# Alternating the up-projection PSUM bank between two banks in the expert body loop, with later product waits on the tensor engine

A Trainium2 kernel in raw Bass, reviewed for correctness before it was run.

## The reference

~~~python
import numpy as np
import jax
import jax.numpy as jnp
def _softmax(x, axis=-1):
    return jax.nn.softmax(x, axis=axis)
def _gelu(x):
    return jax.nn.gelu(x, approximate=True)
def _silu(x):
    return jax.nn.silu(x)
def _sigmoid(x):
    return jax.nn.sigmoid(x)
def _layernorm(x, axis=-1, eps=1e-05):
    m = jnp.mean(x, axis=axis, keepdims=True)
    v = jnp.var(x, axis=axis, keepdims=True)
    return (x - m) / jnp.sqrt(v + eps)
def _scatter_add(tgt, idx, src, axis=0):
    return tgt.at[idx].add(src)
def _segment_sum(src, seg, n):
    return jax.ops.segment_sum(src, seg, n)
kernel_name = 'mk_flamingo_gated_d1_seqx_r4_f5b802'
def setup_inputs(seed: int=0):
    np.random.seed(seed)
    _w = jnp.asarray
    def _rec_inputs():
        import jax
        import jax.numpy as jnp
        _rk = jax.random.key(seed)
        x = 0.5 + 0.2887 * jax.random.normal(jax.random.fold_in(_rk, 1), (4, 512, 512), jnp.float32)
        _lenS = 512 - jax.random.randint(jax.random.fold_in(_rk, 7), (4,), 0, max(1, 512 // 4) + 1, jnp.int32)
        _lenS2 = 512 - jax.random.randint(jax.random.fold_in(_rk, 8), (4,), 0, max(1, 512 // 4) + 1, jnp.int32)
        _ctx_512P = jax.random.normal(jax.random.fold_in(_rk, 11), (4, 16, 128), jnp.float32)
        _ctx_512c = jax.random.dirichlet(jax.random.fold_in(_rk, 511), 0.3 * jnp.ones((16,), jnp.float32), (4, 512))
        _ctx_512t = jnp.einsum('bsk,bkd->bsd', _ctx_512c, _ctx_512P)
        _ctx_512t = _ctx_512t * jax.lax.rsqrt(jnp.mean(jnp.square(_ctx_512t)) + 1e-12) * 0.953939
        ctx_512 = -0.000392918 + 0.999932 * (_ctx_512t + 0.3 * jax.random.normal(jax.random.fold_in(_rk, 611), (4, 512, 128), jnp.float32))
        _g = jax.random.normal(jax.random.fold_in(_rk, 9001), (2, 1), jnp.float32)
        _g = jnp.sign(_g) * jnp.maximum(jnp.abs(_g), 1.0) + (_g == 0) * 1.0
        g_xattn = _g[0]
        g_ffn = _g[1]
        return (x, ctx_512, g_xattn, g_ffn)
    x, ctx_512, g_xattn, g_ffn = _rec_inputs()
    def _L0_xattn_setup():
        import jax, jax.numpy as jnp
        import numpy as np
        B, N, D = (16, 512, 128)
        H = 4
        TOP_K_RATIO = 0.3
        key = jax.random.key(seed)
        k1, k2, k3, k4 = jax.random.split(key, 4)
        h = jax.random.normal(k1, (B, N, D), dtype=jnp.float32)
        adj_raw = jax.random.uniform(k2, (B, N, N), dtype=jnp.float32)
        lim = 1.0 / np.sqrt(D)
        Wq = jax.random.uniform(k3, (D, D), minval=-lim, maxval=lim, dtype=jnp.float32)
        Wk = jax.random.uniform(k4, (D, D), minval=-lim, maxval=lim, dtype=jnp.float32)
        gamma_raw = jnp.float32(-0.85)
        return {'h': h, 'adj_raw': adj_raw, 'Wq': Wq, 'Wk': Wk, 'gamma_raw': gamma_raw}
    _L0_xattn_all = _L0_xattn_setup()
    _L0_xattn_in = {k: v for k, v in _L0_xattn_all.items() if k in ('Wq', 'Wk', 'gamma_raw')}
    del _L0_xattn_all
    def _L0_ffn_setup():
        import jax, jax.numpy as jnp
        import numpy as np
        NUM_ACT = 2
        key = jax.random.key(seed)
        k1, k2, k3, k4, k5 = jax.random.split(key, 5)
        B, S, D, I, E = (4, 128, 512, 1024, 8)
        x = jax.random.normal(k1, (B, S, D), dtype=jnp.float32)
        gate_w = jax.random.normal(k2, (E, D), dtype=jnp.float32) * 0.02
        w1 = jax.random.normal(k3, (E, I, D), dtype=jnp.float32) * 0.02
        w2 = jax.random.normal(k4, (E, D, I), dtype=jnp.float32) * 0.02
        w3 = jax.random.normal(k5, (E, I, D), dtype=jnp.float32) * 0.02
        return {'x': x, 'gate_w': gate_w, 'w1': w1, 'w2': w2, 'w3': w3}
    _L0_ffn_all = _L0_ffn_setup()
    _L0_ffn_in = {k: v for k, v in _L0_ffn_all.items() if k in ('gate_w', 'w1', 'w2', 'w3')}
    del _L0_ffn_all
    return {'x': x, 'ctx_512': ctx_512, 'g_xattn': g_xattn, 'g_ffn': g_ffn, 'L0_xattn_Wq': _L0_xattn_in['Wq'], 'L0_xattn_Wk': _L0_xattn_in['Wk'], 'L0_xattn_gamma_raw': _L0_xattn_in['gamma_raw'], 'L0_ffn_gate_w': _L0_ffn_in['gate_w'], 'L0_ffn_w1': _L0_ffn_in['w1'], 'L0_ffn_w2': _L0_ffn_in['w2'], 'L0_ffn_w3': _L0_ffn_in['w3']}
def reference(x, ctx_512, g_xattn, g_ffn, L0_xattn_Wq, L0_xattn_Wk, L0_xattn_gamma_raw, L0_ffn_gate_w, L0_ffn_w1, L0_ffn_w2, L0_ffn_w3):
    import jax
    import jax.numpy as jnp
    def _L0_xattn_ref(h, adj_raw, Wq, Wk, gamma_raw):
        import jax, jax.numpy as jnp
        import numpy as np
        B, N, D = (16, 512, 128)
        H = 4
        TOP_K_RATIO = 0.3
        b, n, dm = h.shape
        d = dm // H
        Q = (h @ Wq.T).reshape(b, n, H, d).transpose(0, 2, 1, 3)
        K = (h @ Wk.T).reshape(b, n, H, d).transpose(0, 2, 1, 3)
        sim = jnp.einsum('bhnd,bhmd->bnm', Q, K) / (jnp.sqrt(jnp.float32(d)) * H)
        k = max(1, int(n * TOP_K_RATIO))
        topk_vals = jax.lax.top_k(sim, k)[0]
        threshold = topk_vals[:, :, -1:]
        sparse_mask = (sim >= threshold).astype(sim.dtype)
        A_learned = jax.nn.sigmoid(sim) * sparse_mask
        A_learned = (A_learned + jnp.swapaxes(A_learned, -1, -2)) * 0.5
        gamma = jax.nn.sigmoid(gamma_raw)
        return (1.0 - gamma) * adj_raw + gamma * A_learned
    def _L0_ffn_ref(x, gate_w, w1, w2, w3):
        import jax, jax.numpy as jnp
        import numpy as np
        NUM_ACT = 2
        B, S, D = x.shape
        xt = x.reshape(-1, D)
        scores = jnp.einsum('ti,ei->te', xt, gate_w)
        probs = jax.nn.softmax(scores, axis=-1)
        expert_weights, expert_indices = jax.lax.top_k(probs, NUM_ACT)
        expert_weights = expert_weights / expert_weights.sum(axis=-1, keepdims=True)
        x1 = jax.nn.silu(jnp.einsum('ti,eoi->teo', xt, w1))
        x3 = jnp.einsum('ti,eoi->teo', xt, w3)
        expert_outs_all = jnp.einsum('teo,eio->tei', x1 * x3, w2)
        sel = jnp.take_along_axis(expert_outs_all, expert_indices[:, :, None], axis=1)
        out = jnp.einsum('tai,ta->ti', sel, expert_weights)
        return out.reshape(B, S, D)
    x = x + jnp.tanh(g_xattn[0]) * _L0_xattn_ref(ctx_512, _layernorm(x, axis=-1), L0_xattn_Wq, L0_xattn_Wk, L0_xattn_gamma_raw)
    x = x + jnp.tanh(g_ffn[0]) * _L0_ffn_ref(_layernorm(x, axis=-1), L0_ffn_gate_w, L0_ffn_w1, L0_ffn_w2, L0_ffn_w3)
    return x
_drawn_inputs = setup_inputs
def setup_inputs(seed=0):
    import zlib
    import numpy as np
    out = dict(_drawn_inputs(seed))
    spreads = {}
    factors = {}
    for name, (base, spread) in spreads.items():
        noise = np.random.default_rng([zlib.crc32(name.encode()), seed]).standard_normal(out[name].shape)
        drawn = base * np.exp(spread * noise) if base else spread * noise
        out[name] = jnp.asarray(drawn.astype(out[name].dtype))
    for name, factor in factors.items():
        out[name] = (out[name] * factor).astype(out[name].dtype)
    return out
~~~

## The kernel before

This version passed the check below.

Parts that the change does not touch are left out, as marked.

~~~python
from contextlib import ExitStack
import concourse.bass as bass
from concourse import mybir
F32 = mybir.dt.float32
F32R = mybir.dt.float32r
BF16 = mybir.dt.bfloat16
F16 = mybir.dt.float16
I8 = mybir.dt.int8
I32 = mybir.dt.int32
U32 = mybir.dt.uint32
ALU = mybir.AluOpType
ACT = mybir.ActivationFunctionType
AX = mybir.AxisListType
P = 128
B, N, D = 4, 512, 512
TOKENS = B * N
TB = N // P
TILES = B * TB
HALF = TILES // 2
KTH = int(N * 0.3)
SIM_SCALE = 1.0 / (32.0 ** 0.5 * 4.0)
EPS = 1e-5
E, I = 8, 1024
DC = D // P
IC = I // P
COLS = 512
PAIR = 2 * TB
PICKS = 2 * PAIR
EARLY, WRITTEN = 1, 2
PER = TOKENS // P + 2 * EARLY
PLACES = E * PER
REGION = PER * P
META, TOKEN, SCALE, SHIFT = D, D + E, D + E + 1, D + E + 2
ROW = D + E + 3
GROUPS, OPS, OPW = 3, 4, 1024
SEARCH = 4
ON_VECTOR = 3
WINDOW = 8
AIM = KTH - (WINDOW + 1) / 2
NEWTON = 180.5
BIG = 3.0e38
WORK_END = 2064
SCRATCH = TB * N + 2 * N
WARM = 10
EVERY = 2
SIGNED = range(EVERY - 1, TILES, EVERY)
FLAGGED = [t for t in range(TILES) if t not in SIGNED]
RING = 6
AHEAD = 5
HUGE = float(2 ** 100)
PAIR_COLS = 2 * P
WIDE_COLS = PAIR_COLS + P // 2
PAIR_TILES = ((0, P), (P, P))
WIDE_TILES = PAIR_TILES + ((PAIR_COLS, P // 2),)
MOST = 2 * TOKENS // P
BODY_ROWS = 3 * (PER // 2)
NEVER = float(MOST)
FIRST, END, PAIR_TURN, WIDE_AT, THIRD_AT, WIDE_TURN, FRESH_AT, WIDE_SO_FAR, WIDE_IN_ALL = range(9)
ENTRIES, ENTRY_ROW = 9, 12
def build(nc, x, xT, ctxT, wq_rows, wk_rows, gateT, weights, gains, out):
    found = nc.dram_tensor("found", (P + TOKENS + 2 * P, ROW), F32).ap()
# ... lines 62 to 69 left out
    with stack:
        def sb(name, shape, dt=F32, on=stack):
            return on.enter_context(nc.sbuf_tensor(name, shape, dt))
        def sem(name):
            return stack.enter_context(nc.semaphore(name))
# ... lines 75 to 94 left out
        S = front[:, 0:TILES * N].rearrange("p (t n) -> p t n", n=N)
# ... lines 96 to 182 left out
        xT_lo = sb("xT_lo", [P, DC, P], F32R)
        act_g = sb("act_g", [P, 2, COLS])
        h = sb("h", [P, 2, COLS])
        hT_hi = sb("hT_hi", [P, 2, COLS], F32R)
# ... lines 187 to 193 left out
        y_body = sb("y_body", [P, 2, D])
        xT_body_hi = sb("xT_body_hi", [P, DC, WIDE_COLS], F32R)
        xT_body_lo = sb("xT_body_lo", [P, DC, WIDE_COLS], F32R)
        ctx_sb = work[:, 0:2048].rearrange("p (b n) -> p b n", b=B)
        base_score = wk[:, :].rearrange("p (t e) -> p t e", e=E)
        wqk = scratch[:, 0:P]
        ones = scratch[:, P:2 * P]
        sim_stats = scratch[:, 2 * P:2 * P + 6 * TILES].rearrange("p (b i s) -> p b i s", b=B, s=6)
        pads = scratch[:, 512:512 + 3 * ROW].rearrange("p (j n) -> p j n", j=3)
        pad = pads[:, 0, :]
        xT_in_raw = [raw[:, 1 + k // 2, DC * N * (k % 2):DC * N * (k % 2 + 1)].rearrange("p (c n) -> p c n", c=DC) for k in range(B)]
        QT = [work[:, 2048 + N * k:2048 + N * (k + 1)] for k in range(B)]
        flags = [work[:, 4096 + 256 * k:4352 + 256 * k].bitcast(BF16) for k in range(ON_VECTOR)]
        signs = [work[:, 4864 + 128 * k:4992 + 128 * k].bitcast(I8) for k in range(2 * (HALF - ON_VECTOR))]
        over = [work[:, 4096 + 256 * k:4352 + 256 * k].bitcast(BF16) for k in range(HALF)]
        over += [raw[:, 2, 256 * k:256 * (k + 1)].bitcast(BF16) for k in range(HALF)]
        squares_x = raw[:, 2, TILES * P:TILES * P + TB * N].rearrange("p (i n) -> p i n", n=N)
        left_over = work[:, 4096:4096 + N]
        A_at = [scratch[:, 0:2048], work[:, 2048:4096], work[:, 0:2048], work[:, 2048:4096]]
        A = [at.rearrange("p (i n) -> p i n", i=TB) for at in A_at]
        routing = [scratch, xb[:, 2:4, :, :].rearrange("p b i n -> p (b i n)")]
        SLOTS = PICKS * P // 2
        in_slot = [r[:, 0:SLOTS].bitcast(F16).rearrange("p (m s) -> p m s", s=P) for r in routing]
        in_column = [r[:, SLOTS:SLOTS + PICKS * PLACES // 2].bitcast(F16).rearrange("p (m c) -> p m c", m=PICKS) for r in routing]
        early_hot = [in_slot[k][:, 0:PAIR, :] for k in (0, 0, 1)]
        squares = [scratch[:, 0:TB * N].rearrange("p (i n) -> p i n", n=N), A[2]]
        turned = [scratch[0:E, TB * N + N * k:TB * N + N * (k + 1)] for k in range(2)] + [S[0:E, 3 * TB + k, :] for k in range(2)]
        table_f = scratch[:, SCRATCH - ENTRIES * E:SCRATCH]
        over_half_f, odd_f, wide, over_half, odd = (scratch[:, SCRATCH - (ENTRIES + k) * E:SCRATCH - (ENTRIES + k - 1) * E] for k in range(1, 6))
        over_half, odd = over_half.bitcast(I32), odd.bitcast(I32)
        body_rows = scratch[:, TB * N:TB * N + E * BODY_ROWS]
        row_shift = scratch[:, TB * N + E * BODY_ROWS:TB * N + E * BODY_ROWS + 3 * PLACES].rearrange("p (j c) -> p j c", j=3)
        by_chunk = [[w[:, :, :].rearrange("p k (c w m) -> p k c w m", c=DC, w=2) for w in ws] for ws in (w_hi[0:2], w_lo[0:2])]
        by_rows = [w[:, :, :].rearrange("p k (c n) -> p k c n", c=DC) for w in (*w_hi[0:2], *w_lo[0:2])]
        raw_by_rows = [raw[:, q, :].rearrange("p (k c n) -> p k c n", k=OPS, c=DC) for q in range(2)]
        h_chunk_hi = hT_hi[:, :, :].rearrange("p s n -> p (s n)")
        h_chunk_lo = hT_lo[:, :, :].rearrange("p s n -> p (s n)")
        y_tiles = [y[:, :], y_body[:, 0, :], y_body[:, 1, :]]
        token_i = meta[:, :, :, TOKEN - D].bitcast(I32)
        even = [S[:, TB * k:TB * (k + 1), :] for k in (0, 1, 2, 1)]
        bank = [stack.enter_context(nc.psum_tensor(f"bank{k}", [P, COLS], F32)) for k in range(8)]
        GATE, UP, Y_BANK, X_BANK = (0, 2), (1, 3), 7, 6
        H_BANK = (4, 5)
        X_FIRST = 0
        UP_BODY, Y_BODY, X_BODY, X_ENTRY, X_LAST = 1, (4, 5, 3), (6, 7), (6, 3), 0
        base_ps = bank[7][:, 256:256 + TILES * (E + 1)].rearrange("p (t e) -> p t e", e=E + 1)
        gate_ps = bank[6][:, 64:64 + E]
        settled_ps = bank[6][0:1, 64:65]
        scores_ps = [bank[k][:, 128:128 + PAIR * E].rearrange("p (i e) -> p i e", e=E) for k in (7, 5)]
        rank_ps = [bank[k][:, 0:PAIR * E].rearrange("p (i e) -> p i e", e=E) for k in (7, 5)]
        early_ps = bank[7][:, PAIR * E:PAIR * E + 1]
        total_ps = bank[5][:, PAIR * E:PAIR * E + E]
        early_row_ps = bank[7][:, 96:98]
        turned_ps = [bank[k][0:E, :] for k in (4, 6, 4, 6)]
        rows_ps = bank[6][:, 0:PLACES]
        wqk_in, gate_in, gain_in_s = sem("wqk_in"), sem("gate_in"), sem("gain_in_s")
        ctx_in = [sem(f"ctx_in{b}") for b in range(B)]
        x_in = [sem(f"x_in{b}") for b in range(B)]
        xT_in = [sem(f"xT_in{b}") for b in range(B)]
        raw_in = [sem(f"raw_in{q}") for q in range(GROUPS)]
        raw_in_0 = [sem(f"raw_in_0_{q}") for q in range(GROUPS)]
        hi_in = [sem(f"hi_in{q}") for q in range(2)]
        consts = sem("consts")
        wqk_mm, wqk_set = sem("wqk_mm"), sem("wqk_set")
        qk_mm, qk_out, sim_mm, sim_out = sem("qk_mm"), sem("qk_out"), sem("sim_mm"), sem("sim_out")
        sim_moments, sd_set = sem("sim_moments"), sem("sd_set")
        probe_set = [sem("probe_set0"), sem("probe_set1")]
        act_counted = [sem("act_counted0"), sem("act_counted1")]
        probe_final, masked_set = sem("probe_final"), sem("masked_set")
        flag_set, sign_set = sem("flag_set"), sem("sign_set")
        top8_set = sem("top8_set")
        settled_set, settled_mm, thr_set = sem("settled_set"), sem("settled_mm"), sem("thr_set")
        gains_act, gains_set = sem("gains_act"), sem("gains_set")
        mean_x_set, spread_x_set, base_set = sem("mean_x_set"), sem("spread_x_set"), sem("base_set")
        ln1_set, ln2_set, third_added, blank_in = sem("ln1_set"), sem("ln2_set"), sem("third_added"), sem("blank_in")
        sig_set, A_set, AA_mm, x1_set = sem("sig_set"), sem("A_set"), sem("AA_mm"), sem("x1_set")
        x1_stored = [sem(f"x1_stored{b}") for b in range(B)]
        x1_found, meta_found = [sem(f"x1_found{b}") for b in range(B)], [sem(f"meta_found{q}") for q in range(2)]
        scores_mm, meta_set = sem("scores_mm"), sem("meta_set")
        turned_mm, turned_out = sem("turned_mm"), sem("turned_out")
        gate_sums, gate_set, base_mm, base_out, even_out = sem("gate_sums"), sem("gate_set"), sem("base_mm"), sem("base_out"), sem("even_out")
        ones_set, mean_set, spread_set = sem("ones_set"), sem("mean_set"), sem("spread_set")
        lead_set, share_set, mask_set, rank_mm = sem("lead_set"), sem("share_set"), sem("mask_set"), sem("rank_mm")
# ... lines 277 to 291 left out
        gate_chunk_mm, up_chunk_mm, y_chunk_mm = sem("gate_chunk_mm"), sem("up_chunk_mm"), sem("y_chunk_mm")
        silu_chunk, h_chunk, h_chunk_high, h_chunk_set = sem("silu_chunk"), sem("h_chunk"), sem("h_chunk_high"), sem("h_chunk_set")
        def entries(eng, e, needed=(FIRST,)):
            _, values = nc.values_load_multi_w_load_instructions(table[0:1, bass.ds(e * ENTRY_ROW, ENTRIES)], engines=[eng.engine], min_val=0, max_val=MOST,
                                                                   skip_runtime_bounds_check_because="tabulate() counts bodies, of which there are fewer than MOST")
            bounded = {FIRST: MOST - 1, WIDE_SO_FAR: E}
            return [nc.s_assert_within(v, 0, bounded[k]) if k in needed else v for k, v in enumerate(values)]
        block = stack.enter_context(nc.Block())
        @block.sync
# ... lines 301 to 345 left out
        def _(pool):
# ... lines 347 to 486 left out
            with pool.Fori(0, E) as e:
                of = entries(pool, e)
                wide_at = of[WIDE_AT]
                with pool.Fori(of[FIRST], of[END]) as n:
                    nth = pool.snap(n + 1)
                    gather_body(nth)
                    with pool.If(n == 0):
                        pool.nop()
                    with pool.Else():
                        add_body(n + WRITTEN)
                        with pool.If(n == of[THIRD_AT]):
                            add_tile(2, P // 2, third_added)
                        with pool.Else():
                            pool.nop()
                    pool.nop()
            end = pool.value_load(table[0:1, (E - 1) * ENTRY_ROW + END:(E - 1) * ENTRY_ROW + END + 1], min_val=1, max_val=MOST)
            wide_in_all = pool.value_load(table[0:1, E * ENTRY_ROW - ENTRY_ROW + WIDE_IN_ALL:E * ENTRY_ROW - ENTRY_ROW + WIDE_IN_ALL + 1], min_val=0, max_val=E)
            add_body(end + WRITTEN)
            with pool.If(entries(pool, E - 1, ())[WIDE_AT] < MOST):
                add_tile(2, P // 2, third_added)
            with pool.Else():
                pool.nop()
            pool.wait_ge(y_added, end * 32 + 48)
# ... lines 510 to 512 left out
        def _(pe):
# ... lines 514 to 553 left out
            def close_tile(t):
                if t in FLAGGED:
                    pe.wait_ge(flag_set, FLAGGED.index(t) + 1)
                    last = nc.tensor.matmul(bank[t % RING][:, :], minus_huge[:, :], over[t], start=False, stop=True)
                else:
                    pe.wait_ge(sign_set, SIGNED.index(t) + 1)
                    nc.tensor.matmul(bank[t % RING][:, :], huge[:, :], over[t], start=True, stop=False)
# ... lines 561 to 598 left out
            def ranks(q):
# ... lines 600 to 605 left out
                if q == 0:
                    last = nc.tensor.matmul(early_ps, ones_b[:, :], before[:, 1, 0:1], start=True, stop=True)
                else:
                    last = nc.tensor.matmul(total_ps, ones_b[:, :], before[:, 2, :], start=True, stop=True)
                last.then_inc(rank_mm, 1)
# ... lines 611 to 624 left out
            def three(out_ap, hi, lo, hi_w, lo_w, start, stop):
                nc.tensor.matmul(out_ap, hi, hi_w, start=start, stop=False)
                nc.tensor.matmul(out_ap, lo, hi_w, start=False, stop=False)
                return nc.tensor.matmul(out_ap, hi, lo_w, start=False, stop=stop)
            def transpose_x(n, into=X_BANK):
                pe.wait_ge(xn_set, n)
                for c in range(DC):
                    last = nc.tensor.transpose(bank[into][:, c * P:(c + 1) * P], xtile[:, c * P:(c + 1) * P], ident[:, :])
                last.then_inc(xT_mm, 1)
            def first_layer(s, which, c):
                into = (GATE if which == 0 else UP)[s]
                last = three(bank[into][:, :].rearrange("p (k m) -> p k m", k=OPS), xT_hi[:, c, :], xT_lo[:, c, :],
                             by_chunk[0][s][:, :, c, which, :], by_chunk[1][s][:, :, c, which, :], c == 0, c == DC - 1)
                if c == DC - 1 and which == 0:
                    last.then_inc(gate_mm[s], 1)
                return last
            def turn_pair(into):
                for c in range(DC):
                    for j in range(2):
                        at = c % 2 * PAIR_COLS + j * P
                        last = nc.tensor.transpose(bank[into[c // 2]][:, at:at + P], x_body[:, j, c * P:(c + 1) * P], ident[:, :])
                last.then_inc(x_body_mm, 1)
            def turn_last():
                half = P // 2
                for c in range(DC):
                    last = nc.tensor.transpose(bank[X_LAST][:, c * half:(c + 1) * half], x_body[0:half, 2, c * P:(c + 1) * P], ident[0:half, 0:half])
                last.then_inc(x_last_mm, 1)
            def transpose_h(s):
# ... lines 653 to 655 left out
            def second_layer(chunks):
                for k in chunks:
                    s, cols = k // DC, slice(k % DC * P, (k % DC + 1) * P)
                    w_cols = slice(k % 2 * COLS, (k % 2 + 1) * COLS)
                    last = three(bank[Y_BANK][:, :], hT_hi[:, s, cols], hT_lo[:, s, cols], w_hi[2][:, k // 2, w_cols],
                                 w_lo[2][:, k // 2, w_cols], k == 0, k == IC - 1)
                return last
            add_transposed(0, range(TB))
# ... lines 664 to 681 left out
            for g in range(WRITTEN):
# ... lines 683 to 694 left out
                    first_layer(1, 0, c)
                    first_layer(1, 1, c).then_inc(piece_done[1], 1)
                if g == 1:
                    all_blocks(0)
                    all_blocks(1)
                for c in range(2, DC):
                    if g == 0:
                        pe.wait_ge(lo_set[1], c + 1)
                    first_layer(1, 0, c)
                if g == 0:
                    early_blocks(2)
                pe.wait_ge(h_set[0], nth)
                transpose_h(0)
                for c in range(2, DC):
                    first_layer(1, 1, c).then_inc(piece_done[1], 1)
                pe.wait_ge(hT_set[0], nth)
                if g == 0:
                    pe.wait_ge(lo_set[2], 1)
                pe.wait_ge(y_out, nth)
                second_layer([0])
                pe.wait_ge(h_set[1], nth)
                if g == 0:
                    pe.wait_ge(place_set, 2)
                transpose_h(1)
                second_layer([1]).then_inc(piece_done[2], 1)
                pe.wait_ge(hT_set[1], nth)
                for k in range(1, OPS):
                    if k == OPS - 1 and g + 1 < WRITTEN:
                        transpose_x(nth + 1)
                    elif k == OPS - 1:
                        pe.wait_ge(x_body_set, 1)
                        turn_pair(X_ENTRY)
                        turn_last()
                    if g == 0:
                        pe.wait_ge(lo_set[2], k + 1)
                    second_layer([2 * k, 2 * k + 1]).then_inc(piece_done[2], 1)
            def up_or_gate(k, which, cols):
                s, j = k // OPS, k % OPS
                into = bank[UP_BODY] if which else bank[GATE[k % 2]]
                for c in range(DC):
                    last = three(into[:, 0:cols], by_chunk[0][s][:, j, c, which, :], by_chunk[1][s][:, j, c, which, :],
                                 xT_body_hi[:, c, 0:cols], xT_body_lo[:, c, 0:cols], c == 0, c == DC - 1)
                return last
            def y_of(k, tiles):
                at = k % 3 * WIDE_COLS
                w_cols = slice(k % 2 * COLS, (k % 2 + 1) * COLS)
                for j, (first, rows) in enumerate(tiles):
                    cols = slice(at + first, at + first + rows)
                    last = three(bank[Y_BODY[j]][0:rows, :], h_chunk_hi[:, cols], h_chunk_lo[:, cols], w_hi[2][:, k // 2, w_cols],
                                 w_lo[2][:, k // 2, w_cols], k == 0, k == IC - 1)
                last.then_inc(y_chunk_mm, 1)
            pe.wait_ge(table_set, 1)
            with pe.Fori(0, E) as e:
                split = [pe.snap(e * OPS + j + 1) for j in range(OPS)]
                of = entries(pe, e)
                wide_at = of[WIDE_AT]
                with pe.Fori(of[FIRST], of[END]) as n:
                    nth = pe.snap(n + 1)
                    next_nth = pe.snap(n + 2)
                    y_free = pe.snap(n + WRITTEN + 1)
                    chunk = [pe.snap(n * IC + k + 1) for k in range(IC)]
                    def y_chunk(k, tiles):
                        pe.wait_ge(h_chunk_set, chunk[k])
                        pe.wait_ge(lo_set[2], split[k // 2])
                        if k == 0:
                            pe.wait_ge(y_out, y_free)
                        y_of(k, tiles)
                    def body(cols, tiles):
                        pe.wait_ge(xT_body_set, nth)
                        for k in range(IC):
                            pe.wait_ge(lo_set[k // OPS], split[k % OPS])
                            up_or_gate(k, 0, cols).then_inc(gate_chunk_mm, 1)
                            if k > 0:
                                pe.wait_ge(h_chunk, chunk[k - 1])
                            up_or_gate(k, 1, cols).then_inc(up_chunk_mm, 1)
                            if k == 6:
                                pe.wait_ge(x_body_set, next_nth)
                                turn_pair(X_BODY)
                            if k == IC - 1:
                                turn_last()
                            if k >= 2:
                                y_chunk(k - 2, tiles)
                        y_chunk(IC - 2, tiles)
                        y_chunk(IC - 1, tiles)
                    with pe.If(n != wide_at):
                        body(PAIR_COLS, PAIR_TILES)
                    with pe.Else():
                        body(WIDE_COLS, WIDE_TILES)
                    pe.nop()
        @block.scalar
        def _(act):
            act.dma_start(gain_in[:, :], gains.partition_broadcast(P)).then_inc(gain_in_s, 16)
            nc.scalar.preload_act_table(ACT.Sigmoid)
            act.wait_ge(gain_in_s, 16)
            nc.scalar.activation(tanh_x, gain_in[:, 0:1], ACT.Tanh)
            nc.scalar.activation(gamma, gain_in[:, 1:2], ACT.Sigmoid)
            nc.scalar.activation(tanh_f, gain_in[:, 2:3], ACT.Tanh).then_inc(gains_act, 1)
            act.wait_ge(wqk_mm, 1)
            nc.scalar.activation(wqk[:, :], bank[7][:, 0:P], ACT.Copy).then_inc(wqk_set, 1)
            def projected(b):
                act.wait_ge(qk_mm, b + 1)
                nc.scalar.activation(QT[b], bank[4 + b % 2][:, :], ACT.Copy).then_inc(qk_out, 1)
            def similar(b):
                for i in range(TB):
                    act.wait_ge(sim_mm, b * TB + i + 1)
                    nc.scalar.activation(S[:, b * TB + i, :], bank[i][:, :], ACT.Copy).then_inc(sim_out, 1)
            def count(half, k):
                act.wait_ge(probe_set[half], k + 1)
                for n in range(ON_VECTOR, HALF):
                    t = half * HALF + n
                    last = nc.scalar.activation(signs[half * (HALF - ON_VECTOR) + n - ON_VECTOR], S[:, t, :], ACT.Sign,
                                                bias=probe[k % 2][:, t, 0:1], scale=-1.0, accum_out=act_sum[:, t:t + 1])
                last.then_inc(act_counted[half], 1)
            projected(0)
            projected(1)
            similar(0)
            projected(2)
            similar(1)
            projected(3)
            similar(2)
            similar(3)
            count(0, 0)
            for k in range(SEARCH):
                count(1, k)
                if k + 1 < SEARCH:
                    count(0, k + 1)
# ... lines 821 to 826 left out
            def sigmoids(b):
                if b == 0:
# ... lines 829 to 831 left out
                    act.wait_ge(blank_in, 16)
                else:
                    act.wait_ge(masked_set, TILES)
                if b == 3:
# ... lines 836 to 910 left out
            def silu(s, nth):
                act.wait_ge(gate_mm[s], nth)
                nc.scalar.activation(act_g[:, s, :], bank[GATE[s]][:, :], ACT.Silu).then_inc(silu_set[s], 1)
            def h_high(s, nth):
                act.wait_ge(hT_mm[s], nth)
# ... lines 916 to 934 left out
            def last_high(nth):
                act.wait_ge(x_last_mm, nth)
                nc.scalar.activation(xT_body_hi[:, :, PAIR_COLS:WIDE_COLS], bank[X_LAST][:, 0:DC * P // 2].rearrange("p (c n) -> p c n", c=DC),
                                     ACT.Copy).then_inc(x_body_hi, 1)
            normal_body(0)
            act.wait_ge(x_body_mm, 1)
            pair_high(0, X_ENTRY)
            pair_high(1, X_ENTRY)
            last_high(1)
            act.wait_ge(table_set, 1)
            with act.Fori(0, E) as e:
                of = entries(act, e)
                arrived = act.snap(e * 16 + 16)
                with act.Fori(of[FIRST], of[END]) as n:
                    nth = act.snap(n + 1)
                    next_nth = act.snap(n + 2)
                    chunk = [act.snap(n * IC + k + 1) for k in range(IC)]
                    def silu_of(k, cols):
                        act.wait_ge(gate_chunk_mm, chunk[k])
                        nc.scalar.activation(act_g[:, k % 2, 0:cols], bank[GATE[k % 2]][:, 0:cols], ACT.Silu).then_inc(silu_chunk, 1)
                    def chunk_high(k, cols):
                        act.wait_ge(h_chunk, chunk[k])
                        nc.scalar.activation(h_chunk_hi[:, k % 3 * WIDE_COLS:k % 3 * WIDE_COLS + cols], h[:, k % 2, 0:cols],
                                             ACT.Copy).then_inc(h_chunk_high, 1)
                    def fresh_high(k):
                        q, j = k // OPS, k % OPS
                        if j == 0:
                            act.wait_ge(raw_in[q], arrived)
                        act.wait_ge(up_chunk_mm, chunk[k])
                        split_high(q, [j])
                    def fresh_high_2(j):
                        if j == 0:
                            act.wait_ge(raw_in[2], arrived)
                        act.wait_ge(y_chunk_mm, chunk[2 * j + 1])
                        split_high(2, [j])
                    def body(cols, turn):
                        for k in range(IC - 1):
                            silu_of(k, cols)
                            chunk_high(k, cols)
                            if turn:
                                fresh_high(k)
                            if k == 2:
                                with act.If(n == of[FRESH_AT]):
                                    split_high(1, [OPS - 1])
                                    split_high(2, [2, 3])
                                with act.Else():
                                    act.nop()
                            if turn and k in (4, 6):
                                fresh_high_2(k // 2 - 2)
                            if k == 4:
                                normal_body(nth)
                        silu_of(IC - 1, cols)
                        act.wait_ge(x_body_mm, next_nth)
                        act.wait_ge(up_chunk_mm, chunk[IC - 1])
                        pair_high(0, X_BODY)
                        chunk_high(IC - 1, cols)
                        pair_high(1, X_BODY)
                        last_high(next_nth)
                    with act.If(n == of[PAIR_TURN]):
                        body(PAIR_COLS, True)
                    with act.Else():
                        with act.If(n == of[WIDE_TURN]):
                            body(WIDE_COLS, True)
                        with act.Else():
                            with act.If(n == of[WIDE_AT]):
                                body(WIDE_COLS, False)
                            with act.Else():
                                body(PAIR_COLS, False)
                            act.nop()
                        act.nop()
                    act.nop()
        @block.vector
        def _(dve):
            V = nc.vector
# ... lines 1009 to 1134 left out
            rows_settled = dve.value_load(settled_i[0:1, 0:1], min_val=0, max_val=TOKENS)
            with dve.If(rows_settled < TOKENS):
                with dve.Fori(0, TILES) as t:
                    V.tensor_copy(left_over, S[:, bass.ds(t, 1), :].squeeze(1))
# ... lines 1139 to 1148 left out
                    dve.drain()
            with dve.Else():
                dve.nop()
            V.memset(small[:, 3:4], 0.0).then_inc(thr_set, 1)
# ... lines 1153 to 1253 left out
            def early_slots(step):
# ... lines 1255 to 1261 left out
                for i in range(PAIR):
                    last = V.tensor_scalar(early_hot[step][:, i, :], from_one[:, 0:P] if step == 0 else from_one[:, P:2 * P],
                                           early_slot[:, i:i + 1], None, ALU.is_equal)
                last.then_inc(early_hot_set, 1)
# ... lines 1266 to 1333 left out
            def order_rows():
# ... lines 1335 to 1339 left out
                for j in range(3):
                    most = PER // 2 if j < 2 else PER // 2 - 1
                    tiles = slice(j, j + 2 * most - 1, 2)
                    V.scalar_tensor_tensor(body_rows[:, :].rearrange("p (e n j) -> p e n j", e=E, j=3)[:, :, 0:most, j],
# ... lines 1344 to 1346 left out
            def place_rows(experts):
                for e in experts:
                    skip = 3 * (WRITTEN // 2) if e == 0 else 0
                    at = 0 if e == 0 else dve.value_load(table[0:1, e * ENTRY_ROW + FIRST:e * ENTRY_ROW + FIRST + 1], min_val=1, max_val=MOST)
                    V.tensor_copy(rows_at[:, bass.ds(at * 3, BODY_ROWS - skip)], body_rows[:, e * BODY_ROWS + skip:(e + 1) * BODY_ROWS])
                    dve.drain()
# ... lines 1353 to 1364 left out
            def last_low(done):
                dve.wait_ge(x_body_hi, done)
                V.tensor_tensor(xT_body_lo[:, :, PAIR_COLS:WIDE_COLS], bank[X_LAST][:, 0:DC * P // 2].rearrange("p (c n) -> p c n", c=DC),
                                xT_body_hi[:, :, PAIR_COLS:WIDE_COLS].bitcast(F32), ALU.subtract).then_inc(xT_body_set, 1)
            def scale_tile(j):
                rows = WIDE_TILES[j][1]
                V.tensor_scalar(y_tiles[j][0:rows, :], bank[Y_BODY[j]][0:rows, :], weight_body[1][0:rows, j:j + 1], None, ALU.mult)
            def scale_body(done, added):
                dve.wait_ge(y_chunk_mm, done)
# ... lines 1374 to 1400 left out
            def product(s, nth, ups):
                dve.wait_ge(silu_set[s], nth)
                dve.wait_ge(piece_done[s], ups)
                V.tensor_tensor(h[:, s, :], bank[UP[s]][:, :], act_g[:, s, :], ALU.mult).then_inc(h_set[s], 1)
            def h_low(s, nth):
                dve.wait_ge(hhi_set[s], nth)
# ... lines 1407 to 1451 left out
            slots_and_columns(1)
            split_low(2, 0, [1])
            h_low(1, 1)
            split_low(2, 0, range(2, OPS))
            x_low(2)
            slots(0)
            scale_y(0, 0, OPS)
            take_meta()
            slots(1)
            product(0, 2, 2 * OPS)
            order_rows()
            place_rows([0])
            next_rows(0)
            h_low(0, 2)
            product(1, 2, 2 * OPS)
            h_low(1, 2)
            tabulate()
            place_rows([1])
            pair_low(0, 1, X_ENTRY)
            pair_low(1, 2, X_ENTRY)
            last_low(3)
            scale_y(0, 1, 2 * OPS)
            place_rows(range(2, E))
            with dve.Fori(0, E) as e:
                of = entries(dve, e, (FIRST, WIDE_SO_FAR))
                thirds_before = dve.snap(of[WIDE_SO_FAR] * 16)
                thirds = dve.snap(of[WIDE_SO_FAR] * 16 + 16)
                after = dve.snap(e + 1)
                before_e = dve.snap(e - 1)
                with dve.Fori(of[FIRST], of[END]) as n:
                    chunk = [dve.snap(n * IC + k + 1) for k in range(IC)]
                    x_highs = [dve.snap(n * 3 + k + 4) for k in range(3)]
                    done_before = dve.snap(n * IC)
                    added_before = dve.snap(n * 32 + 16)
                    nth = dve.snap(n + 1)
                    def chunk_product(k, cols):
                        dve.wait_ge(silu_chunk, chunk[k])
                        dve.wait_ge(up_chunk_mm, chunk[k])
                        V.tensor_tensor(h[:, k % 2, 0:cols], bank[UP_BODY][:, 0:cols], act_g[:, k % 2, 0:cols], ALU.mult).then_inc(h_chunk, 1)
                    def chunk_low(k, cols):
                        at = slice(k % 3 * WIDE_COLS, k % 3 * WIDE_COLS + cols)
                        dve.wait_ge(h_chunk_high, chunk[k])
                        V.tensor_tensor(h_chunk_lo[:, at], h[:, k % 2, 0:cols], h_chunk_hi[:, at].bitcast(F32),
                                        ALU.subtract).then_inc(h_chunk_set, 1)
                    def body(cols, turn):
                        take_body(e)
                        next_rows(nth)
                        for k in range(IC - 1):
                            chunk_product(k, cols)
                            if k == 0:
                                with dve.If(n == 0):
                                    dve.nop()
                                with dve.Else():
                                    scale_body(done_before, added_before)
                                    with dve.If(n == of[THIRD_AT]):
                                        scale_third(thirds_before)
                                    with dve.Else():
                                        no_third(thirds)
                                    pass_tokens()
                                keep_body()
                            chunk_low(k, cols)
                            if turn:
                                split_low(k // OPS, e, [k % OPS])
                            if k == 2:
                                with dve.If(n == of[FRESH_AT]):
                                    split_low(1, before_e, [OPS - 1])
                                    split_low(2, e, [2, 3])
                                with dve.Else():
                                    dve.nop()
                            if turn and k in (4, 6):
                                split_low(2, after, [k // 2 - 2])
                        chunk_product(IC - 1, cols)
                        pair_low(0, x_highs[0], X_BODY)
                        chunk_low(IC - 1, cols)
                        pair_low(1, x_highs[1], X_BODY)
                        last_low(x_highs[2])
                    with dve.If(n == of[PAIR_TURN]):
                        body(PAIR_COLS, True)
                    with dve.Else():
                        with dve.If(n == of[WIDE_TURN]):
                            body(WIDE_COLS, True)
                        with dve.Else():
                            with dve.If(n == of[WIDE_AT]):
                                body(WIDE_COLS, False)
                            with dve.Else():
                                body(PAIR_COLS, False)
                            dve.nop()
                        dve.nop()
                    dve.nop()
            end = dve.value_load(table[0:1, (E - 1) * ENTRY_ROW + END:(E - 1) * ENTRY_ROW + END + 1], min_val=1, max_val=MOST)
            of = entries(dve, E - 1, (WIDE_SO_FAR,))
            scale_body(end * IC, end * 32 + 16)
            with dve.If(of[WIDE_AT] < MOST):
                scale_third(of[WIDE_SO_FAR] * 16 + 16)
            with dve.Else():
                no_third(of[WIDE_SO_FAR] * 16 + 16)
            pass_tokens()
def kernel(x, ctx_512, g_xattn, g_ffn, L0_xattn_Wq, L0_xattn_Wk, L0_xattn_gamma_raw, L0_ffn_gate_w,
# ... lines 1550 to 1556 left out
    first = np.stack([w1, w3], axis=0).reshape(2, E, 2, OPS, P, DC, P).transpose(1, 6, 2, 3, 5, 0, 4)
    second = w2.reshape(E, D, IC, P).transpose(0, 3, 2, 1)
    arrays = {
        "x": plain(x).reshape(TOKENS, D),
# ... lines 1561 to 1569 left out
    aps = [nc.dram_tensor(k, a.shape, mybir.dt.from_np(a.dtype), kind="ExternalInput").ap() for k, a in arrays.items()]
    out = nc.dram_tensor("out", (TOKENS + 3 * P, D), F32, kind="ExternalOutput").ap()
# ... lines 1572 to 1575 left out
~~~

## The change

In the expert loop the tensor engine used one PSUM bank for every up projection, so each chunk waited for the vector engine's product of the chunk before. The change alternates the up projection between bank 1 and bank 7, so that a chunk waits only for the product two chunks back. The last two chunks stay on bank 1 because bank 7 must be free for the next body's transposes, and a separate wait guards those transposes. The two branches that choose the wide or the pair body are also swapped.

~~~diff
--- before.py
+++ after.py
@@ -234,9 +234,9 @@
         bank = [stack.enter_context(nc.psum_tensor(f"bank{k}", [P, COLS], F32)) for k in range(8)]
         GATE, UP, Y_BANK, X_BANK = (0, 2), (1, 3), 7, 6
         H_BANK = (4, 5)
         X_FIRST = 0
-        UP_BODY, Y_BODY, X_BODY, X_ENTRY, X_LAST = 1, (4, 5, 3), (6, 7), (6, 3), 0
+        UP_BODY, Y_BODY, X_BODY, X_ENTRY, X_LAST = (1, 7, 1, 7, 1, 7, 1, 1), (4, 5, 3), (6, 7), (6, 3), 0
         base_ps = bank[7][:, 256:256 + TILES * (E + 1)].rearrange("p (t e) -> p t e", e=E + 1)
         gate_ps = bank[6][:, 64:64 + E]
         settled_ps = bank[6][0:1, 64:65]
         scores_ps = [bank[k][:, 128:128 + PAIR * E].rearrange("p (i e) -> p i e", e=E) for k in (7, 5)]
@@ -729,9 +729,9 @@
                         pe.wait_ge(lo_set[2], k + 1)
                     second_layer([2 * k, 2 * k + 1]).then_inc(piece_done[2], 1)
             def up_or_gate(k, which, cols):
                 s, j = k // OPS, k % OPS
-                into = bank[UP_BODY] if which else bank[GATE[k % 2]]
+                into = bank[UP_BODY[k]] if which else bank[GATE[k % 2]]
                 for c in range(DC):
                     last = three(into[:, 0:cols], by_chunk[0][s][:, j, c, which, :], by_chunk[1][s][:, j, c, which, :],
                                  xT_body_hi[:, c, 0:cols], xT_body_lo[:, c, 0:cols], c == 0, c == DC - 1)
                 return last
@@ -763,24 +763,25 @@
                         pe.wait_ge(xT_body_set, nth)
                         for k in range(IC):
                             pe.wait_ge(lo_set[k // OPS], split[k % OPS])
                             up_or_gate(k, 0, cols).then_inc(gate_chunk_mm, 1)
-                            if k > 0:
-                                pe.wait_ge(h_chunk, chunk[k - 1])
+                            if k >= 2:
+                                pe.wait_ge(h_chunk, chunk[k - 2] if k < IC - 1 else chunk[k - 1])
                             up_or_gate(k, 1, cols).then_inc(up_chunk_mm, 1)
                             if k == 6:
                                 pe.wait_ge(x_body_set, next_nth)
+                                pe.wait_ge(h_chunk, chunk[k - 1])
                                 turn_pair(X_BODY)
                             if k == IC - 1:
                                 turn_last()
                             if k >= 2:
                                 y_chunk(k - 2, tiles)
                         y_chunk(IC - 2, tiles)
                         y_chunk(IC - 1, tiles)
-                    with pe.If(n != wide_at):
+                    with pe.If(n == wide_at):
+                        body(WIDE_COLS, WIDE_TILES)
+                    with pe.Else():
                         body(PAIR_COLS, PAIR_TILES)
-                    with pe.Else():
-                        body(WIDE_COLS, WIDE_TILES)
                     pe.nop()
         @block.scalar
         def _(act):
             act.dma_start(gain_in[:, :], gains.partition_broadcast(P)).then_inc(gain_in_s, 16)
@@ -1486,9 +1487,9 @@
                     nth = dve.snap(n + 1)
                     def chunk_product(k, cols):
                         dve.wait_ge(silu_chunk, chunk[k])
                         dve.wait_ge(up_chunk_mm, chunk[k])
-                        V.tensor_tensor(h[:, k % 2, 0:cols], bank[UP_BODY][:, 0:cols], act_g[:, k % 2, 0:cols], ALU.mult).then_inc(h_chunk, 1)
+                        V.tensor_tensor(h[:, k % 2, 0:cols], bank[UP_BODY[k]][:, 0:cols], act_g[:, k % 2, 0:cols], ALU.mult).then_inc(h_chunk, 1)
                     def chunk_low(k, cols):
                         at = slice(k % 3 * WIDE_COLS, k % 3 * WIDE_COLS + cols)
                         dve.wait_ge(h_chunk_high, chunk[k])
                         V.tensor_tensor(h_chunk_lo[:, at], h[:, k % 2, 0:cols], h_chunk_hi[:, at].bitcast(F32),
~~~

## The check

The check is the build for the chip, then a run in the instruction-level simulator with its race detector on. The run must end, and the outputs must be finite and agree with the reference within bounds. The ways it can end:

A. it passes
B. a data race: two accesses to the same memory (SBUF, PSUM or DRAM) that nothing orders, a PSUM bank conflict among them
C. a semaphore race: a wait that different increments can meet, or an increment or clear that is not ordered with a wait and can change what the wait sees
D. deadlock or hang: instructions wait on each other for ever, whether the build finds the cycle, the simulator stops, or the run times out
E. NaN or inf turns up in an output or on the way
F. wrong values: finite, but they differ from the reference by more than the check allows
G. a read of memory that was never written or still holds another tile's data, or an access out of bounds
H. the build refuses the kernel: no space, an operand or instruction that the hardware rules do not allow, or a check of the builder such as low-precision accumulation
I. the chip stops the program with an error

## The review, before the run

**Up banks inside a trip.** `UP_BODY` is (1,7,1,7,1,7,1,1).
- For k = 2..6 the previous user of the bank is chunk k-2, and `wait_ge(h_chunk, chunk[k - 2])` stands before the up matmuls.
- Chunk 7 reuses bank 1 straight after chunk 6 and waits for `chunk[6]`.
- `turn_pair(X_BODY)` writes bank 7 after chunk 5 used it. The new `chunk[k - 1]` wait at k = 6 is product 5.
- `turn_last` writes bank 0, last read by silu 6. The `chunk[6]` wait at k = 7 covers it.
- The vector engine reads `bank[UP_BODY[k]]` with the same index.

These are safe.

**Up banks across trips.** `xT_body_set` for the next trip comes from `last_low`, after product 7 and `pair_low(1, ...)`. Banks 1 and 7 are therefore free at the start of trips n ≥ 1.

**Gate banks.** This place deserves the least trust. `up_or_gate(k, 0, cols)` writes `bank[GATE[k % 2]]`, bank 0 or 2. `silu_of(k - 2)` on the scalar engine reads that bank.

The earliest signal back to the tensor engine that silu k-2 has finished is product k-2, through `h_chunk`. The old wait for `chunk[k - 1]` in iteration k put product k-2 before gate k, because iteration k-1 had already waited for it. The new wait comes after the gate matmuls and asks for less:
- Gate 2 on bank 0 needs silu 0. Iterations 0 and 1 contain no `h_chunk` wait, so nothing orders the pair.
- Gate 3 on bank 2 needs silu 1. Only product 0 has been waited for.
- Gates 4, 5 and 6 need silu 2, 3 and 4. Only products 1, 2 and 3 are covered.
- Gate 7 needs silu 5. The added wait before `turn_pair` happens to cover it.

Other waits do not help. `y_chunk(k - 3)` waits for `h_chunk_set` of chunk k-3, and the scalar engine runs `chunk_high(k - 3)` before silu k-2. `lo_set` counts weight splits that do not follow this trip's silu k-2. Gate k-2, up k-2, gate k-1 and up k-1 may take long enough in practice, but that is time and not an order. The PSUM page of the Trainium skill says such an overlap on one bank and quadrant is neither arbitrated nor stalled.

**Bank 7 at the first trip.** This is a second suspect. Bank 7 is also `Y_BANK` of the two early bodies. The vector engine runs `last_low(3)`, which raises `xT_body_set` to 1, and only then `scale_y(0, 1, 2 * OPS)`, which should drain `Y_BANK`; its body is not shown. The tensor engine needs `xT_body_set` 1 and then reaches up 1 on bank 7 with no `h_chunk` wait. `wait_ge(y_out, y_free)`, with value 3, comes only in `y_chunk(0)` at k = 2. Before the change, bank 7 was first written at k = 6, after that wait.

**SBUF buffers.**
- `act_g`: silu k follows `chunk_high(k - 1)`, which waits for product k-1, so product k-2 is done.
- `h`: product k waits for `silu_chunk`, and silu k follows `chunk_high(k - 1)`, which waits for product k-1; that product was issued after `chunk_low(k - 2)`, which waits for `h_chunk_high`.
- `h_chunk_hi` and `h_chunk_lo`, three slots: chunk k is written after up k, which follows `y_chunk(k - 3)` in tensor order.
- Weights: `fresh_high(k)` still waits for `up_chunk_mm`.

**Counts and deadlock.** Increments per trip are unchanged: eight on each chunk semaphore. Every new wait asks for a product whose matmuls were issued earlier. The swapped branches select the same bodies.

**Shapes and numerics.** A 320-column fp32 output fits a bank. Each group starts with `c == 0`, and no other group is open in that bank. The arithmetic is unchanged.

The wait was re-derived for the up bank alone, although it also protected the gate banks.

Chances: A 8%, B 85%, C 2%, D 1%, E 0.5%, F 2%, G 0.5%, H 0.5%, I 0.5%.

Forecast: B

## The result

The version failed with a data race.

~~~text
PsumBankConflict: PSUM bank conflict (core 0): PE WRITE(bank7) and the earlier DVE READ(bank7) both use PSUM bank 7, partitions 0-31, and nothing orders them: the earlier instruction is DVE instruction #434 and engine PE is only synchronized with DVE instructions through #433. Two engines may not access one 2048-byte PSUM bank within the same 32-partition quadrant at the same time, reads included and whether or not their bytes overlap (here partitions 0-127 on DVE and 0-127 on PE): the bank is one single-ported RAM per partition and the hardware does not arbitrate. On trn2 the NEFF runs to completion and NRT reports TRAINIUM_NC_ERROR_TYPE_PSUM_COLLISION (NRT_EXEC_COMPLETED_WITH_ERR, code 1004), a colliding read can return corrupted data and a colliding Activation or DVE write is mostly dropped; measured for every pairing of a PE write, an Activation read or write and a DVE read or write in one block, clean across quadrants and across banks. Order the two with a semaphore wait, or put them on different banks. (neuron-cc's scheduler fences such pairs, in a pass concourse does not run; Tile serializes the accesses to each PSUM bank.)
Prior Instruction I-3303 : DVE TensorScalarPtr wait:S[y_added]>=32 out=[dt.float32@y_set:[[512, 128], [1, 512]]] in=[dt.float32@bank7_set:[[512, 128], [1, 512]], dt.float32@meta_now_set:[[8, 128], [1, 1]]] op0=AluOpType.mult reverse0=False op1=AluOpType.bypass reverse1=False apply_transpose=False is_tensor_scalar_addr=False is_scalar_tensor_tensor=False is_tensor_tensor_scan=False negate_second_output=False  update:S[y_out]++1
Current Instruction I-1564 :  PE Matmult out=[dt.float32@bank7_set:[[512, 128], [1, 256]]] in=[dt.float32r@xT_body_hi_set:[[1280, 128], [1, 256]], dt.float32r@w0_hi_set+1152:[[4096, 128], [1, 128]]] start_tensor_calc=True stop_tensor_calc=False tile_size=(128, 128) tile_position=(0, 0) 
~~~

## The repair

A later version passed the same check. Against the failing version:

~~~diff
--- before.py
+++ after.py
@@ -229,19 +229,19 @@
         h_chunk_hi = hT_hi[:, :, :].rearrange("p s n -> p (s n)")
         h_chunk_lo = hT_lo[:, :, :].rearrange("p s n -> p (s n)")
         y_tiles = [y[:, :], y_body[:, 0, :], y_body[:, 1, :]]
         token_i = meta[:, :, :, TOKEN - D].bitcast(I32)
         even = [S[:, TB * k:TB * (k + 1), :] for k in (0, 1, 2, 1)]
         bank = [stack.enter_context(nc.psum_tensor(f"bank{k}", [P, COLS], F32)) for k in range(8)]
         GATE, UP, Y_BANK, X_BANK = (0, 2), (1, 3), 7, 6
         H_BANK = (4, 5)
         X_FIRST = 0
-        UP_BODY, Y_BODY, X_BODY, X_ENTRY, X_LAST = (1, 7, 1, 7, 1, 7, 1, 1), (4, 5, 3), (6, 7), (6, 3), 0
+        UP_BODY, Y_BODY, X_BODY, X_ENTRY, X_LAST = (1, 6, 1, 6, 1, 6, 1, 1), (4, 5, 3), (6, 7), (6, 3), 0
         base_ps = bank[7][:, 256:256 + TILES * (E + 1)].rearrange("p (t e) -> p t e", e=E + 1)
         gate_ps = bank[6][:, 64:64 + E]
         settled_ps = bank[6][0:1, 64:65]
         scores_ps = [bank[k][:, 128:128 + PAIR * E].rearrange("p (i e) -> p i e", e=E) for k in (7, 5)]
         rank_ps = [bank[k][:, 0:PAIR * E].rearrange("p (i e) -> p i e", e=E) for k in (7, 5)]
         early_ps = bank[7][:, PAIR * E:PAIR * E + 1]
         total_ps = bank[5][:, PAIR * E:PAIR * E + E]
         early_row_ps = bank[7][:, 96:98]
         turned_ps = [bank[k][0:E, :] for k in (4, 6, 4, 6)]
@@ -757,21 +757,23 @@
                         pe.wait_ge(h_chunk_set, chunk[k])
                         pe.wait_ge(lo_set[2], split[k // 2])
                         if k == 0:
                             pe.wait_ge(y_out, y_free)
                         y_of(k, tiles)
                     def body(cols, tiles):
                         pe.wait_ge(xT_body_set, nth)
                         for k in range(IC):
                             pe.wait_ge(lo_set[k // OPS], split[k % OPS])
+                            if k >= 2:
+                                pe.wait_ge(h_chunk, chunk[k - 2])
                             up_or_gate(k, 0, cols).then_inc(gate_chunk_mm, 1)
-                            if k >= 2:
-                                pe.wait_ge(h_chunk, chunk[k - 2] if k < IC - 1 else chunk[k - 1])
+                            if k == IC - 1:
+                                pe.wait_ge(h_chunk, chunk[k - 1])
                             up_or_gate(k, 1, cols).then_inc(up_chunk_mm, 1)
                             if k == 6:
                                 pe.wait_ge(x_body_set, next_nth)
                                 pe.wait_ge(h_chunk, chunk[k - 1])
                                 turn_pair(X_BODY)
                             if k == IC - 1:
                                 turn_last()
                             if k >= 2:
                                 y_chunk(k - 2, tiles)
~~~

## Which parts matter

Each of these was run through the same check:

- only the part of the repair at lines 238 to 238 (from `UP_BODY, Y_BODY, X_BODY, X_ENTRY, X_LAST = (1, 7, 1, 7, 1, 7, 1, 1), (`) of the failing version: failed with a data race ("PsumBankConflict: PSUM bank conflict (core 0): PE WRITE(bank0) and the earlier Activation READ(bank0) both use PSUM bank 0, partitions 0-31, and nothing orders them: the earlier instruction is Activation instruction #154 and engine PE is only synchronized with Activation instructions through #153. Two engines may not access one 2048-byte PSUM bank within the same 32-partition quadrant at the same time, reads included and whether or not their bytes overlap (here partitions 0-127 on Activation and 0-127 on PE): the bank is one single-ported RAM per partiti")
- only the part of the repair at lines 766 to 768 (from `up_or_gate(k, 0, cols).then_inc(gate_chunk_mm, 1)`) of the failing version: failed with a data race, as before

## Why

**What the tool names.** The writer is a PE matmul into `bank7` with 256 columns, so it belongs to the pair body. Its weight is `w0_hi` at offset 1152. In `by_chunk`, one chunk `j` spans 4 × 2 × 128 = 1024 elements and `which = 1` adds 128, so 1152 is j = 1, c = 0, `which = 1`. This is the first matmul of `up_or_gate(1, 1, cols)`, and `UP_BODY[1]` is 7.

The reader is a DVE multiply from `bank7` into `y` that raises `y_out`. That is the drain of `Y_BANK`, the sum left by an early body. Its lines are left out, but the call `scale_y(0, 1, 2 * OPS)` fits, since it is the only one printed after `last_low(3)`.

**Order of events.** On DVE, `last_low(3)` comes first and raises `xT_body_set`; `scale_y(0, 1, 2 * OPS)` comes next. On PE, the first trip needs only `pe.wait_ge(xT_body_set, nth)` with nth = 1 and the `lo_set` waits. It then issues gate 0, up 0, gate 1 and up 1. Neither k = 0 nor k = 1 holds an `h_chunk` wait. The wait that does cover the drain, `pe.wait_ge(y_out, y_free)`, stands in `y_chunk(0)`, which is called at k = 2. The message agrees: PE is ordered through DVE #433 and the drain is #434.

Before the change, bank 7 was first written in the loop by `turn_pair(X_BODY)` at k = 6, after that wait. In trips n ≥ 1 the `xT_body_set` wait refers to a `last_low` issued after this drain.

**A second fault.** The old `chunk[k - 1]` wait in one iteration also kept the next iteration's gate matmul behind the silu that reads the same gate bank. The new wait stands after the gate matmuls, so gate 2 may write bank 0 while silu 0 reads it. PE reaches up 1 before gate 2, so bank 7 was reported first.

**What the repair does.** The part runs decide that both parts are needed.
- `(1, 6, 1, 6, 1, 6, 1, 1)` moves chunks 1, 3 and 5 to bank 6; chunk 7 stays on bank 1. At entry the calls that fit a read of bank 6 are `pair_high(0, X_ENTRY)` on the scalar engine and `pair_low(0, 1, X_ENTRY)` on the vector engine, whose bodies are left out. `last_low(3)` waits for the first through `x_body_hi` and follows the second in program order, so the existing `xT_body_set` wait covers both reads. Alone, this part removes the bank 7 report and exposes PE against Activation on bank 0.
- `pe.wait_ge(h_chunk, chunk[k - 2])` before gate k orders it after product k-2, which itself waited for `silu_chunk`. Alone, this part still fails with a data race.

Together they supply real order, so they cure the races. The wait for `chunk[k - 1]` at k = 7 is the failing version's condition in the same place, between gate 7 and up 7, written as its own `if`. The swapped `If` branches and the wait before `turn_pair` stay in the passing version and have nothing to do with the fault.

**Not settled.** The bank 0 report prints no instructions. Gate 2 against silu 0 fits it, but the chunk is not proved. Keeping bank 7 and waiting for `y_out` before up 1 is not run.

## On a chip

The PSUM page of the Trainium skill says that such an overlap on one bank and quadrant is not arbitrated: the run ends with status 1004 and the read can return wrong data. By the code, if up 1 started before the drain it would also overwrite part of the early body's sum (the first 256 columns in a pair body), a plain wrong result. Whether the two meet on a chip depends on timing, which nothing shown measures.

## The review in hindsight

The forecast of B was right, and both races are in the review. The step that matched the report is "Bank 7 at the first trip": `last_low(3)` raises `xT_body_set` before `scale_y(0, 1, 2 * OPS)`, PE reaches up 1 with no `h_chunk` wait, and the `y_out` wait comes only at k = 2. The gate bank finding is supported by the run with only the bank change, which failed on bank 0 between PE and Activation.

The flaw is one of rank. The review gave the gate banks as the place of least trust, called bank 7 "a second suspect", and closed with a sentence that names only the gate banks as the cause. In PE order, up 1 stands in iteration 1 and the first exposed gate in iteration 2, so bank 7 was the earlier place to fail.

## What to carry to other kernels

When a buffer or PSUM bank is given a second use, list its users before the loop as well as those inside it, and check the first trip separately: a wait that covered the old first use may stand after the new one. When a wait is loosened or moved, list every resource it protected, including those covered only because a later instruction on the same engine followed it. After one race is explained, keep looking, because the tool stops at the first and another may lie behind it.
